# A change to a kernel

A Trainium2 kernel in raw Bass. Each change is traced through the code before it is run; then its result is given, and at the end why.

## The kernel

This version passes the check below. Parts that the changes do not touch are left out, as marked.

~~~python
from contextlib import ExitStack, contextmanager
import concourse.bass as bass
from concourse import mybir
P = 128
ALU = mybir.AluOpType
ACT = mybir.ActivationFunctionType
F32 = mybir.dt.float32
I32 = mybir.dt.int32
AX_X = mybir.AxisListType.X
WIN = 64
LAG = 2
CAPACITY_FACTOR = 1.25
# ... lines 13 to 15 left out
LN_TILES = 7
LN_BUFS = 4
MOST_FINS = 6
C_IDENT, C_TRI, C_IOTA, C_HALVES, C_ODD, C_RANK, C_SEG = 0, 128, 256, 320, 384, 448, 456
def segments_of(tiles):
    if tiles >= 90:
        last = [25, 25, 23]
        return [tiles - sum(last)] + last
    return [tiles - tiles // 2, tiles // 2]
def capacity_of(tokens, experts):
    return max(1, -int(-CAPACITY_FACTOR * tokens // experts))
def layout_of(n, e, experts):
    tiles = -(-n // P)
    edge_tiles = -(-e // P)
# ... lines 30 to 35 stand in the diff
    for c in caps:
# ... lines 37 to 43 stand in the diff
def paces_of(products, iterations):
    for pattern in ([2, 3, 3], [3, 3, 3], [4, 4, 3], [4, 4, 4]):
        paces = [2] + [pattern[j % 3] for j in range(iterations - 1)]
        if sum(paces) >= products:
            return paces
    return paces
def steps_of(tiles, seg, ffn, per_step):
    steps = [dict(agg=0), dict(agg=1)]
    node = f = k0 = place = 0
    last = len(seg) - 1
    ends = [seg[0], sum(seg[:last]), tiles]
    products, paces = [], [0] * tiles
    def plan_products(s):
        end = k0 + ffn[s] - EXTRA
        for k in range(k0, end):
            first = [("turn", k)] if k == k0 else []
            ahead = k + 2 < end
            products.append(first + [("layer1", k)] + [("rows", k + 2), ("weights1", k + 2)] * ahead)
            products.append([("turn", k + 1)] * (k + 1 < end) + [("layer2", k)] + [("weights2", k + 2)] * ahead)
    def take(it, n, s):
        n = min(n, len(products))
        if n:
            it["ops"] = [(max(0, i - n + 3) if n > 1 else 0, kind, k, buffer_of(s, last))
                         for i in range(n) for kind, k in products[i]]
            del products[:n]
    def fins(it, ready):
# ... lines 70 to 101 left out
    steps.append(dict(rank=tiles - 1, plan=last, slots=last))
    fins(steps[-1], ends[1])
    steps.append(dict(sched=last))
# ... lines 105 to 115 left out
    before = None
# ... lines 117 to 122 left out
MOVING = ("agg", "node", "rank", "fin", "done")
# ... lines 124 to 159 left out
def gnn_moe_kernel(nc, x, src_t, dst_t, w_t, w_gnn, b_gnn, gate_w, gate_b, w1, b1, w2, b2, consts, limits,
                   zeros, out, sizes):
    N, D = x.shape
    E8 = gate_w.shape[2]
    F = b1.shape[1] * b1.shape[2]
    FC = F // P
    KD = D // P
    HALF = FC // 2
# ... lines 168 to 173 stand in the diff
    NC, FINS = sizes["aggregate"], sizes["fins"]
    LATE_FINS = 2 * FINS
    WINDOWS = NC // WIN
    S = len(SEG)
    KTOT = sum(FFN)
    ROWS = BASE[-1]
    STEPS = steps_of(NT, SEG, FFN, FINS)
    TIMELINE = timeline_of(STEPS, NT)
    LN_ROWS = P * LN_TILES
    LN_FULL = N // LN_ROWS
    assert D == 2 * P and E8 == 8 and min(SEG) >= 7 and max(FFN) <= 48 and LAST_ROWS > 0
    ln_dram = nc.dram_tensor("normed", (N, D), F32).ap()
    x2_dram = nc.dram_tensor("x_after_gnn", (N, D), F32).ap()
    hbuf = nc.dram_tensor("rows_by_expert", (ROWS, D), F32).ap()
    KBUF = [0, FFN[0], sum(FFN[:-1]), KTOT]
    ybuf = [nc.dram_tensor(f"expert_outputs{g}", (max(KBUF[g + 1] - KBUF[g], 1) * P, D), F32).ap() for g in range(3)]
    with ExitStack() as ctx:
        def sb(name, shape, dt=F32):
            return ctx.enter_context(nc.sbuf_tensor(name, shape, dt))
        def psum(name, shape):
            return ctx.enter_context(nc.psum_tensor(name, shape, F32))
        def sem(name):
            return ctx.enter_context(nc.semaphore(name))
        aggT = sb("aggT", [P, KD, NC])
# ... lines 198 to 205 stand in the diff
        cst = sb("cst", [P, C_SEG + E8 * S])
        ones = sb("ones", [P, P])
        eps = sb("eps", [P, 1])
        wg_sb = sb("wg_sb", [P, KD, D])
# ... lines 210 to 215 stand in the diff
        hTs = sb("hTs", [P, KD, P])
        st6 = sb("st6", [P, 6])
        mv = sb("mv", [P, 2])
# ... lines 219 to 222 left out
        slot_i = sb("slot_i", [P, 1], I32)
        slots = sb("slots", [P, NT])
        chosen = sb("chosen", [P, NT])
        gain = sb("gain", [P, NT])
        seen = sb("seen", [P, E8])
        offs = sb("offs", [P, E8])
        WSZ = KD * F + FC * D + FC + D
        wsl = sb("wsl", [P, 2, WSZ])
        hin = sb("hin", [P, 2, D])
        hTf = sb("hTf", [P, KD, P])
        hmid = sb("hmid", [P, FC, P])
        yrow = sb("yrow", [P, 2, D])
# ... lines 235 to 241 stand in the diff
        finite = sb("finite", [P, NT])
        flag_i = sb("flag_i", [1, 2], I32)
        flag_bc = sb("flag_bc", [P, 1])
        ps_agg = psum("ps_agg", [P, 2, 512])
# ... lines 246 to 250 left out
        ident = cst[:, C_IDENT:C_IDENT + P]
        tri = cst[:, C_TRI:C_TRI + P]
        iota = cst[:, C_IOTA:C_IOTA + WIN]
        halves = cst[:, C_HALVES:C_HALVES + WIN]
        oddity = cst[:, C_ODD:C_ODD + WIN]
        rank8 = cst[:, C_RANK:C_RANK + E8]
        def w1_at(b):
            return wsl[:, b, 0:KD * F].rearrange("p (k f) -> p k f", k=KD)
        def w2_at(b):
            return wsl[:, b, KD * F:KD * F + FC * D].rearrange("p (c d) -> p c d", c=FC)
        def b1_at(b):
            return wsl[:, b, KD * F + FC * D:KD * F + FC * D + FC]
# ... lines 263 to 265 left out
        def ln_buf(u):
            return ln_space[:, u * LN_TILES * D:(u + 1) * LN_TILES * D].rearrange("p (t d) -> p t d", d=D)
        agg_flat = aggT[:, :, :].rearrange("p k c -> p (k c)")
        def yg_at(place):
# ... lines 270 to 280 stand in the diff
        s_memset = sem("s_memset")
        s_lnx = [sem(f"s_lnx{u}") for u in range(LN_BUFS)]
        s_lnmv = sem("s_lnmv")
        s_lnsd = sem("s_lnsd")
        s_lnrs = sem("s_lnrs")
        s_lny = sem("s_lny")
        s_lnst = [sem(f"s_lnst{u}") for u in range(LN_BUFS)]
# ... lines 288 to 292 left out
        s_flag = sem("s_flag")
        g_idx, g_msg, g_onehot, g_mm, g_dve = (sem(q) for q in ("g_idx", "g_msg", "g_onehot", "g_mm", "g_dve"))
        s_idx = [sem(f"s_idx{q}") for q in range(3)]
# ... lines 296 to 303 stand in the diff
            sem(q) for q in ("s_tr", "s_hTs", "s_log", "s_ls", "s_exp", "s_choice", "s_rank", "s_route", "s_scat"))
        s_slink, s_slotlink, s_ends, s_plan, s_pad, s_dummy = (
            sem(q) for q in ("s_slink", "s_slotlink", "s_ends", "s_plan", "s_pad", "s_dummy"))
# ... lines 307 to 318 left out
        def finite_col(f, r):
            return finite[0:r, bass.ds(f, 1)]
        def known(value):
            return isinstance(value, int)
        def later(value):
            return not (known(value) and value == 0)
        def hold(eng, name, semaphore, value):
            eng.wait_ge(semaphore, value)
            if not known(value):
                eng.sem_inc(s_held[name], 1)
        class Links:
            def __init__(self, eng, name, semaphore, start):
                self.eng, self.name, self.semaphore, self.start, self.n = eng, name, semaphore, start, 0
            def mark(self, instruction):
                instruction.then_inc(self.semaphore, 1)
                self.n += 1
            def wait(self):
                hold(self.eng, self.name, self.semaphore, self.start + self.n)
            def __call__(self, instruction):
                self.mark(instruction)
                self.wait()
# ... lines 340 to 346 left out
        def walk(eng, steps, sched=None, extra=None):
            used = {kind: [0] * LATE_FINS for kind in ("fin", "done")}
            for count, body, strides in TIMELINE:
# ... lines 350 to 361 left out
                with iterations(eng, count) as t:
                    here = {kind: list(of) for kind, of in used.items()}
                    for it in body:
                        at = {x: it[x] + t * strides.get(x, 0) if x in it else None for x in MOVING}
# ... lines 366 to 404 left out
        def half(k, b):
# ... lines 406 to 412 left out
        LN_TOTAL = LN_FULL + (N > LN_FULL * LN_ROWS)
# ... lines 414 to 434 left out
        def _(sp):
            sp.dma_start(dst_i, dst_t).then_inc(s_dst, 16)
            def load(b, u, again):
                if again is not None:
                    hold(sp, "sp", s_lnst[u], again)
                sp.dma_start(ln_buf(u), x[bass.ds(b * LN_ROWS, LN_ROWS), :].rearrange(
                    "(p t) d -> p t d", t=LN_TILES)).then_inc(s_lnx[u], 16)
# ... lines 442 to 464 left out
            if left % P:
                sp.dma_start(ln_buf(u)[0:left % P, left // P, :], x[N - left % P:N, :]).then_inc(s_lnx[u], 16)
# ... lines 467 to 475 left out
            def rows(k, b):
                first = sp.snap(sp.value_load(plan[0:1, bass.ds(k * 4 + 1, 1)], min_val=0, max_val=ROWS - P))
                if not (known(k) and k < 2):
                    hold(sp, "sp", s_ft, k - 1)
                sp.dma_start(hin[:, b, :], hbuf[bass.ds(first, P), :]).then_inc(s_hin[b], 16)
# ... lines 481 to 505 left out
            def load_x(n):
# ... lines 507 to 510 left out
                sp.dma_start(xt[0:r, :], x[bass.ds(n * P, r), :]).then_inc(s_xt, 16)
            def steps(a, n, m, ops, fins, done, it):
# ... lines 513 to 515 left out
                if n is not None:
                    r = rows_of(n)
                    hold(sp, "sp", s_x2, n + 1)
                    sp.dma_start(x2_dram[bass.ds(n * P, r), :], xt[0:r, :]).then_inc(s_x2st, 16)
                if fins and not later(fins[0][0]):
                    sp.wait_ge(s_x2st, 16 * NT)
                    sp.wait_ge(s_aggS, NT)
                for f, place, used in fins:
# ... lines 524 to 526 left out
                    sp.dma_start(xg_at(place)[0:r, :], x2_dram[bass.ds(f * P, r), :]).then_inc(s_xg[place], 16)
                experts_work(ops(1))
                experts_work(ops(2))
            def sched(s):
# ... lines 531 to 535 left out
                for e in range(E8):
                    row = sp.value_load(pads[0:1, s * E8 + e:s * E8 + e + 1], min_val=0, max_val=ROWS - P)
                    sp.dma_start(hbuf[bass.ds(row, P), :], zeros).then_inc(s_pad, 16)
# ... lines 539 to 549 left out
            def extra(s):
# ... lines 551 to 554 left out
                def skip():
                    for k, b in extra_tiles(s):
                        for signal, size in ((s_hin, 16), (s_w1, 32), (s_w2, 32)):
                            sp.wait_ge(signal[b], size * half(k, b))
# ... lines 559 to 564 left out
            with sp.If(redo >= 1):
                def again(f, r):
                    if later(f):
                        hold(sp, "sp", r_out, f * 16)
                    sp.dma_start(xg_at(1)[0:r, :], x2_dram[bass.ds(f * P, r), :]).then_inc(r_in, 16)
                    hold(sp, "sp", r_dve, f * LINKS_REDO + LINKS_REDO)
                    sp.dma_start(out[bass.ds(f * P, r), :], xg_at(1)[0:r, :]).then_inc(r_out, 16)
                each_row_tile(sp, again)
                sp.wait_ge(r_out, 16 * NT)
# ... lines 574 to 576 left out
        def _(pool):
            pool.memset(aggT[:, :, :], 0.0).then_inc(s_zero, 1)
# ... lines 579 to 603 left out
            def steps(a, n, m, ops, fins, done, it):
# ... lines 605 to 611 left out
                if fins and not later(fins[0][0]):
                    pool.wait_ge(s_aggS, NT)
# ... lines 614 to 650 left out
        def _(act):
# ... lines 652 to 656 left out
            def normalize(b, u, tiles):
                small = ln_small[:, u, 0:tiles, :]
                hold(act, "act", s_lnrs, b + 1)
                for t in range(tiles):
                    r = ln_rows(b, t)
                    last = nc.scalar.activation(ln_buf(u)[0:r, t, :], ln_buf(u)[0:r, t, :], ACT.Identity,
                                                bias=small[0:r, t, 9:10], scale=small[0:r, t, 8:9])
                last.then_inc(s_lny, 1)
# ... lines 665 to 673 left out
                else:
                    act.dma_start(ln_dram[bass.ds(b * LN_ROWS, LN_ROWS), :].rearrange(
                        "(p t) d -> p t d", t=LN_TILES), ln_buf(u)).then_inc(s_lnst[u], 16)
            ln_batches(act, deviation, normalize)
            def relu(k, b):
                hold(act, "act", s_w1[b], half(k, b) * 32 + 32)
                for c in range(FC):
                    if c % HALF == 0:
                        hold(act, "act", s_l1, k * 2 + c // HALF + 1)
                    ins = nc.scalar.activation(hmid[:, c, :], ps_h[:, c, :], ACT.Relu, bias=b1_at(b)[:, c:c + 1])
                    if c % HALF == HALF - 1:
                        ins.then_inc(s_relu, 1)
            def experts_work(ops, between=()):
                between = list(between)
                for kind, k, b, to in ops:
# ... lines 689 to 692 left out
                    elif kind == "layer2":
                        row = act.snap(act.value_load(plan[0:1, bass.ds(k * 4 + 2, 1)], min_val=0,
                                                      max_val=(KBUF[to + 1] - KBUF[to] - 1) * P))
                        hold(act, "act", s_y, k + 1)
                        act.dma_start(ybuf[to][bass.ds(row, P), :], yrow[:, b, :]).then_inc(s_yst[b], 16)
                check(between)
            def check(tiles):
                for f, place, used in tiles:
                    r = rows_of(f)
                    hold(act, "act", s_fin, f + 1)
                    nc.scalar.activation(junk[0:r, :], xg_at(place)[0:r, :], ACT.Copy, scale=0.0,
# ... lines 704 to 711 stand in the diff
                    hold(act, "act", s_added[2], min(n + LAG, NG) if known(n) else n + LAG)
                    if later(n):
                        hold(act, "act", s_n1, n)
                    nc.scalar.copy(aggS[:, :, :], aggT[:, :, bass.ds(n * P, P)]).then_inc(s_aggS, 1)
                if m is not None:
# ... lines 717 to 727 stand in the diff
                        hold(act, "act", s_log, n)
                    nc.scalar.copy(hTs[:, :, :], ps_tr[:, 0:D].rearrange("p (k t) -> p k t", k=KD)
                                   ).then_inc(s_hTs, 1)
                experts_work(ops(2))
            def extra(s):
                def skip():
                    act.wait_ge(s_relu, 2 * extra_tiles(s)[0][0])
                    act.sem_inc(s_relu, 2 * EXTRA)
                    for k, b in extra_tiles(s):
                        act.wait_ge(s_yst[b], 16 * half(k, b))
                        act.sem_inc(s_yst[b], 16)
                to = buffer_of(s, S - 1)
                if_needed(act, s, lambda k, b: experts_work([("layer1", k, b, to), ("layer2", k, b, to)]), skip)
            walk(act, steps, extra=extra)
        @block.tensor
# ... lines 743 to 750 stand in the diff
            pe.wait_ge(s_pre, 2)
            nc.tensor.transpose(ps_tr[0:1, 0:P], chk[:, 0:1], ident).then_inc(s_prepe, 1)
            pe.wait_ge(s_pre, 3)
            nc.tensor.matmul(ps_tr[:, P:P + 1], ones[0:1, :], chk[0:1, 2:3], start=True, stop=True
                             ).then_inc(s_prepe, 1)
            pe.wait_ge(s_flag, 1)
            fast = pe.value_load(flag_i[0:1, 0:1], min_val=0, max_val=1)
            with pe.If(fast < 1):
                with pe.Fori(0, NG) as g:
                    hold(pe, "pe", g_msg, g * (16 * G) + 16 * G)
                    with pe.Fori(0, WINDOWS) as w:
                        hold(pe, "pe", g_onehot, g * WINDOWS + w + 1)
                        for k in range(KD):
                            for j in range(G):
                                last = nc.tensor.matmul(ps_agg[:, 0, k * WIN:(k + 1) * WIN],
                                                        msg[:, j, k * P:(k + 1) * P], onehot[:, j, :],
                                                        start=j == 0, stop=j == G - 1)
                        last.then_inc(g_mm, 1)
            with pe.Else():
                pe.sem_inc(s_held["pe"], 1)
# ... lines 771 to 786 stand in the diff
                    hold(pe, "pe", s_x2, n)
                for k in range(KD):
                    last = nc.tensor.matmul(ps_x2[:, 0:D], aggS[:, k, :], wg_sb[:, k, :],
                                            start=k == 0, stop=k == KD - 1)
                last.then_inc(s_n1, 1)
            def turn_node(n):
                hold(pe, "pe", s_h, n + 1)
                if later(n):
                    hold(pe, "pe", s_route, n)
                for k in range(KD):
                    last = nc.tensor.transpose(ps_tr[:, k * P:(k + 1) * P], hrow[:, k * P:(k + 1) * P], ident)
                last.then_inc(s_tr, 1)
            def logits(n):
                hold(pe, "pe", s_hTs, n + 1)
                for k in range(KD):
                    last = nc.tensor.matmul(ps_tr[:, D:D + E8], hTs[:, k, :], gw_sb[:, k, :],
                                            start=k == 0, stop=k == KD - 1)
                last.then_inc(s_log, 1)
# ... lines 805 to 811 left out
            def turn_ffn(k, b):
# ... lines 813 to 815 left out
                for q in range(KD):
                    last = nc.tensor.transpose(ps_in[:, q * P:(q + 1) * P], hin[:, b, q * P:(q + 1) * P], ident)
                last.then_inc(s_ft, 1)
            def layer1(k, b):
                hold(pe, "pe", s_hTf, k + 1)
                hold(pe, "pe", s_w1[b], half(k, b) * 32 + 32)
                for c in range(FC):
                    for q in range(KD):
                        last = nc.tensor.matmul(ps_h[:, c, :], w1_at(b)[:, q, c * P:(c + 1) * P], hTf[:, q, :],
                                                start=q == 0, stop=q == KD - 1)
                    if c % HALF == HALF - 1:
                        last.then_inc(s_l1, 1)
            def layer2(k, b):
                hold(pe, "pe", s_w2[b], half(k, b) * 32 + 32)
                if later(k):
                    hold(pe, "pe", s_y, k)
                for c in range(FC):
                    if c % HALF == 0:
                        hold(pe, "pe", s_relu, k * 2 + c // HALF + 1)
                    last = nc.tensor.matmul(ps_y[:, 0:D], hmid[:, c, :], w2_at(b)[:, c, :],
                                            start=c == 0, stop=c == FC - 1)
                last.then_inc(s_l2, 1)
# ... lines 838 to 841 left out
            def steps(a, n, m, ops, fins, done, it):
                if a is not None:
                    sub(a, 0)
# ... lines 845 to 860 stand in the diff
                def work(k, b):
                    turn_ffn(k, b)
                    layer1(k, b)
# ... lines 864 to 872 left out
            nc.tensor.transpose(ps_tr[0:1, 0:P], fix[:, 0:1], ident).then_inc(s_redope, 1)
        @block.vector
        def _(dve):
# ... lines 876 to 878 left out
            def moments(b, u, tiles):
                small = ln_small[:, u, 0:tiles, :]
                hold(dve, "dve", s_lnx[u], ln_stores(u) if known(b) and b == LN_FULL
                     else b // LN_BUFS * 16 + 16 if known(b) else (b - u) * (16 // LN_BUFS) + 16)
                for t in range(tiles):
                    r = ln_rows(b, t)
                    last = dve.bn_stats(small[0:r, t, 0:6], ln_buf(u)[0:r, t, :])
                last.then_inc(s_lnc, 1)
                hold(dve, "dve", s_lnc, b + 1)
                for t in range(tiles):
                    r = ln_rows(b, t)
                    last = dve.bn_aggr(small[0:r, t, 6:8], small[0:r, t, 0:6])
                last.then_inc(s_lnmv, 1)
            def scales(b, u, tiles):
                link = Links(dve, "dve", s_lnl, b * 2)
                small = ln_small[:, u, 0:tiles, :]
# ... lines 895 to 899 left out
            dve.memset(ln_small[:, :, :, :], 0.0).then_inc(s_memset, 1)
            dve.wait_ge(s_memset, 3)
            link = Links(dve, "dve", sem("s_prelink"), 0)
            dve.wait_ge(s_dst, 16)
# ... lines 904 to 919 stand in the diff
            def scales_and_next(b, u, tiles):
                scales(b, u, tiles)
                if known(b):
                    if b < LN_TOTAL - 1:
                        moments(b + 1, (u + 1) % LN_BUFS, ln_tiles(b + 1))
                else:
                    moments(b + 1, (u + 1) % LN_BUFS, LN_TILES)
# ... lines 927 to 936 stand in the diff
            dve.sem_inc(s_pre, 1)
            dve.wait_ge(s_prepe, 2)
            link(dve.tensor_reduce(chk[0:1, 1:2], ps_tr[0:1, 0:P], AX_X, ALU.min))
            link(dve.tensor_scalar(chk[0:1, 2:3], chk[0:1, 1:2], 0.0, None, ALU.is_ge))
            dve.sem_inc(s_pre, 1)
            link.mark(dve.tensor_copy(flag_i[0:1, 0:1], chk[0:1, 2:3]))
            dve.wait_ge(s_prepe, 3)
            link.mark(dve.tensor_copy(flag_bc[:, :], ps_tr[:, P:P + 1]))
            link.mark(dve.memset(seen[:, :], 0.0))
            link.mark(dve.memset(hrow[:, :], 0.0))
            link.mark(dve.memset(xt[:, :], 0.0))
            link.mark(dve.tensor_copy(offs[:, :], cst[:, C_SEG:C_SEG + E8]))
            link.mark(dve.memset(finite[:, :], 0.0))
            link.wait()
            dve.sem_inc(s_flag, 1)
            dve.wait_ge(s_zero, 1)
            fast = dve.value_load(flag_i[0:1, 0:1], min_val=0, max_val=1)
# ... lines 954 to 969 stand in the diff
                        wlink(dve.tensor_tensor(
                            onehot[:, :, :], onehot[:, :, :],
                            fix[:, 32:32 + G].unsqueeze(2).to_broadcast([P, G, WIN]), ALU.mult))
                        dve.sem_inc(g_onehot, 1)
                        hold(dve, "dve", g_mm, g * WINDOWS + w + 1)
                        columns = aggT[:, :, bass.ds(w * WIN, WIN)]
                        wlink(dve.tensor_tensor(
                            columns, columns, ps_agg[:, 0, 0:KD * WIN].rearrange("p (k c) -> p k c", k=KD), ALU.add))
                        wlink(dve.tensor_scalar(at, at, -float(WIN), None, ALU.add))
# ... lines 979 to 982 left out
            def prep(a, q):
                n = SUBS[q]
                col = a * G + OFF[q]
                dve.tensor_copy(idx[:, OFF[q]:OFF[q] + n], src_sb[:, bass.ds(col, n)]).then_inc(s_idx[q], 1)
                hot = onehot[:, OFF[q]:OFF[q] + n, :]
                dve.tensor_tensor(hot, iota.unsqueeze(1).to_broadcast([P, n, WIN]),
                                  rel[:, bass.ds(col, n)].unsqueeze(2).to_broadcast([P, n, WIN]), ALU.is_equal
                                  ).then_inc(s_eq, 1)
                hold(dve, "dve", s_eq, a * 3 + q + 1)
# ... lines 992 to 1005 stand in the diff
                link(dve.tensor_tensor(xt[:, :], xt[:, :], bg_sb[:, :], ALU.add))
            def norm_a(n, link):
                hold(dve, "dve", s_n1, n + 1)
                link.mark(dve.tensor_tensor(xt[:, :], xt[:, :], ps_x2[:, 0:D], ALU.add))
# ... lines 1010 to 1014 left out
            def norm_b(n, link):
                hold(dve, "dve", s_sd, n + 1)
                link(dve.reciprocal(rs[:, :], sd[:, :]))
                if later(n):
                    hold(dve, "dve", s_scat, n * 16)
                dve.tensor_scalar(hrow[:, :], xt[:, :], mv[:, 0:1], rs[:, 0:1], ALU.subtract, ALU.mult
# ... lines 1021 to 1023 left out
            def route_a(n, link):
                hold(dve, "dve", s_log, n + 1)
                link(dve.tensor_tensor(cols8(0), ps_tr[:, D:D + E8], gb_sb[:, :], ALU.add))
                link(dve.tensor_reduce(sc[:, 0:1], cols8(0), AX_X, ALU.max))
                link.mark(dve.tensor_scalar(cols8(1), cols8(0), sc[:, 0:1], None, ALU.subtract))
# ... lines 1029 to 1051 left out
            def copy_in(k, b):
# ... lines 1053 to 1055 left out
                dve.tensor_copy(hTf[:, :, :], ps_in[:, 0:D].rearrange("p (k t) -> p k t", k=KD)).then_inc(s_hTf, 1)
            def expert_out(k, b):
# ... lines 1058 to 1061 left out
                dve.tensor_tensor(yrow[:, b, :], ps_y[:, 0:D], b2_at(b), ALU.add).then_inc(s_y, 1)
            def final_index(f, place, used):
                if later(used):
                    hold(dve, "dve", s_yg[place], used * 16)
                dve.tensor_copy(yidx[:, place:place + 1], slots[:, bass.ds(f, 1)]).then_inc(s_yidx, 1)
            def final(f, place, used):
# ... lines 1068 to 1070 left out
                dve.scalar_tensor_tensor(out=xg_at(place)[0:r, :], in0=yg_at(place)[0:r, :],
                                         scalar=gain[0:r, bass.ds(f, 1)], in1=xg_at(place)[0:r, :],
                                         op0=ALU.mult, op1=ALU.add).then_inc(s_fin, 1)
            def experts_work(ops):
                for kind, k, b, to in ops:
                    if kind == "turn":
                        copy_in(k, b)
                    elif kind == "layer2":
                        expert_out(k, b)
            def steps(a, n, m, ops, fins, done, it):
                link = Links(dve, "dve", s_nlink, n * LINKS_NODE) if n is not None else None
                pieces = planning(it["plan"]) if "plan" in it else iter(())
                for fin in fins:
                    final_index(*fin)
# ... lines 1085 to 1112 stand in the diff
            def planning(s):
                T, K, k0 = SEG[s], FFN[s], sum(FFN[:s])
                link = Links(dve, "dve", s_slink, s * LINKS_PLAN)
# ... lines 1116 to 1118 left out
                ek, stk, at, odd = (fix2[:, 48 + j * 48:48 + j * 48 + K] for j in range(4))
                segrow = cst[:, C_SEG + s * E8:C_SEG + (s + 1) * E8]
                dve.wait_ge(s_route, sum(SEG[:s + 1]))
                link(dve.tensor_tensor(rows, seen[:, :], offs[:, :], ALU.add))
                link(dve.tensor_copy(pads[0:1, s * E8:(s + 1) * E8], rows[0:1, :]))
                dve.sem_inc(s_ends, 1)
                link(dve.tensor_tensor(n8, rows, segrow, ALU.subtract))
                link(dve.tensor_scalar(n8, n8, 1.0 / P, None, ALU.mult))
                cmp = fix[:, 0:E8 * (T + 1)].rearrange("p (e q) -> p e q", e=E8)
                link(dve.tensor_tensor(cmp, io[:, 0:T + 1].unsqueeze(1).to_broadcast([P, E8, T + 1]),
                                       n8.unsqueeze(2).to_broadcast([P, E8, T + 1]), ALU.is_lt))
                link(dve.tensor_reduce(nt, cmp, AX_X, ALU.add))
                link(dve.tensor_copy(cum, nt))
                for e in range(1, E8):
                    link(dve.tensor_tensor(cum[:, e:e + 1], cum[:, e:e + 1], cum[:, e - 1:e], ALU.add))
                yield
                half_tiles = fix[:, 0:WIN]
# ... lines 1136 to 1170 left out
            def point_to_outputs(s):
# ... lines 1172 to 1179 left out
                part, step = slots[:, n0:n0 + T], fix2[:, 48:48 + T]
# ... lines 1181 to 1199 left out
            dve.wait_ge(s_checked, NT)
# ... lines 1201 to 1210 left out
            with dve.If(redo >= 1):
                def again(f, r):
# ... lines 1213 to 1215 left out
                    dve.tensor_copy(yidx[:, 0:1], slots[:, bass.ds(f, 1)]).then_inc(r_idx, 1)
# ... lines 1217 to 1228 left out
def kernel(**inputs):
    import numpy as np
    import concourse.bacc as bacc
    from concourse.bass_utils import run_bass_kernel_spmd
    x = np.ascontiguousarray(inputs["x"])
    N, D = x.shape
# ... lines 1235 to 1237 left out
    z = layout_of(N, edges, experts)
    NT, COLS, S = z["tiles"], z["columns"], len(z["seg"])
    def by_tile(a, fill):
        a = np.asarray(a)
        whole = np.full(COLS * P, fill, a.dtype)
        whole[:edges] = a
        return np.ascontiguousarray(whole.reshape(COLS, P).T)
    consts = np.zeros((P, C_SEG + experts * S), np.float32)
    consts[:, C_IDENT:C_IDENT + P] = np.eye(P)
    consts[:, C_TRI:C_TRI + P] = np.triu(np.ones((P, P)), 1)
    consts[:, C_IOTA:C_IOTA + WIN] = np.arange(WIN)
    consts[:, C_HALVES:C_HALVES + WIN] = np.arange(WIN) // 2
    consts[:, C_ODD:C_ODD + WIN] = np.arange(WIN) % 2
# ... lines 1251 to 1257 stand in the diff
        return np.ascontiguousarray(np.moveaxis(a.reshape(*lead, r // P, P, c), -3, -2))
    arrays = dict(
        x=x, src_t=by_tile(inputs["src"], 0), dst_t=by_tile(inputs["dst"], N - 1),
        w_t=by_tile(inputs["edge_weight"], 0),
        w_gnn=rows(np.asarray(inputs["L0_gnn_W"]).T, P), b_gnn=np.asarray(inputs["L0_gnn_b"]).reshape(1, D),
        gate_w=rows(inputs["L0_ffn_gate_w"], P), gate_b=np.asarray(inputs["L0_ffn_gate_b"]),
        w1=rows(inputs["L0_ffn_w1"], P),
        b1=np.ascontiguousarray(np.asarray(inputs["L0_ffn_b1"]).reshape(experts, F // P, P).transpose(0, 2, 1)),
        w2=rows(inputs["L0_ffn_w2"], P),
        b2=np.ascontiguousarray(np.broadcast_to(np.asarray(inputs["L0_ffn_b2"])[:, None, :], (experts, P, D))),
        consts=consts, limits=np.ascontiguousarray(limits), zeros=np.zeros((P, D), np.float32),
# ... lines 1269 to 1272 left out
    out = nc.dram_tensor("out_x", (N, D), F32, kind="ExternalOutput").ap()
# ... lines 1274 to 1276 left out
~~~

## The check

Each version is built for the chip and then run in the instruction-level simulator with its race detector on. The run must end, and the outputs must be finite and agree with the reference within bounds. A version can fail by a data race, a semaphore race, a deadlock, NaN or inf, wrong values, a read of memory that it has not written, or a refusal by the build. The simulator fills memory that was never written with NaN and refuses most reads of bytes that still belong to an earlier tile.

## Change 1, to the kernel above

~~~diff
--- before.py
+++ after.py
@@ -30,6 +30,7 @@
     group = -(-edge_tiles // tiles)
     third = -(-group // 3)
     subs = [third, third, group - 2 * third]
+    halves = [[-(-n // 2), n // 2] for n in subs]
     seg = segments_of(tiles)
     caps = [P * (t + 1) for t in seg]
     base = [0]
@@ -37,7 +38,7 @@
         base.append(base[-1] + (experts + 1) * c)
     columns = -(-(n + WIN) // WIN) * WIN
     fins = min(MOST_FINS, columns // (4 * P))
-    return dict(tiles=tiles, aggregate=columns, fins=fins, group=group, subs=subs, seg=seg, caps=caps, base=base,
+    return dict(tiles=tiles, aggregate=columns, fins=fins, group=group, subs=subs, halves=halves, seg=seg, caps=caps, base=base,
                 columns=(tiles + 1) * group, ffn=[t + experts - 1 for t in seg])
 def buffer_of(s, last):
     return 2 if s == last else min(s, 1)
@@ -168,6 +169,10 @@
     NT, G, SUBS, SEG, CAPS, BASE, COLS, FFN = (sizes[q] for q in (
         "tiles", "group", "subs", "seg", "caps", "base", "columns", "ffn"))
     OFF = [0, SUBS[0], SUBS[0] + SUBS[1]]
+    HALVES = sizes["halves"]
+    BASES = 2 * len(SUBS)
+    HALF_OFF = [OFF[q] + h * HALVES[q][0] for q in range(3) for h in range(2)]
+    HALF_LEN = [HALVES[q][h] for q in range(3) for h in range(2)]
     NG = NT
     LAST_ROWS = N - (NT - 1) * P
     CAP = capacity_of(N, E8)
@@ -198,8 +203,8 @@
         src_sb = sb("src_sb", [P, COLS], I32)
         rel = sb("rel", [P, COLS])
         wgt = sb("wgt", [P, COLS])
-        base_bc = sb("base_bc", [P, 3 * (NG + 1)])
-        base_i = sb("base_i", [1, 3 * (NG + 1)], I32)
+        base_bc = sb("base_bc", [P, BASES * (NG + 1)])
+        base_i = sb("base_i", [1, BASES * (NG + 1)], I32)
         msg = sb("msg", [P, G, D])
         onehot = sb("onehot", [P, G, WIN])
         idx = sb("idx", [P, G], I32)
@@ -210,6 +215,7 @@
         bg_sb = sb("bg_sb", [P, D])
         gw_sb = sb("gw_sb", [P, KD, E8])
         gb_sb = sb("gb_sb", [P, E8])
+        pairs = sb("pairs", [P, 2, D])
         aggS = sb("aggS", [P, KD, P])
         xt = sb("xt", [P, D])
         hrow = sb("hrow", [P, D])
@@ -235,7 +241,7 @@
         plan = sb("plan", [1, 4 * KTOT], I32)
         pads = sb("pads", [1, E8 * S], I32)
         more_i = sb("more_i", [1, S], I32)
-        junk = sb("junk", [P, D])
+        junk = pairs[:, 0, :]
         fix = sb("fix", [P, 2 * D])
         fix2 = sb("fix2", [P, D])
         yidx = sb("yidx", [P, LATE_FINS], I32)
@@ -270,11 +276,11 @@
             return agg_flat[:, place * D:(place + 1) * D]
         def xg_at(place):
             return agg_flat[:, (LATE_FINS + place) * D:(LATE_FINS + place + 1) * D]
-        ln_small = sb("ln_small", [P, LN_BUFS, LN_TILES, 10])
+        ln_small = fix[:, 0:LN_BUFS * LN_TILES * 10].rearrange("p (u t c) -> p u t c", u=LN_BUFS, t=LN_TILES)
         msg_flat = msg[:, :, :].rearrange("p g d -> p (g d)")
         dst_i = msg_flat[:, 0:COLS].bitcast(I32)
-        lim_sb = msg_flat[:, COLS:COLS + 3 * (NG + 1)]
-        chk = msg_flat[:, COLS + 3 * (NG + 1):COLS + 6 * (NG + 1) + 8]
+        lim_sb = msg_flat[:, COLS:COLS + BASES * (NG + 1)]
+        chk = msg_flat[:, COLS + BASES * (NG + 1):COLS + 2 * BASES * (NG + 1) + 8]
         s_const = sem("s_const")
         s_dst = sem("s_dst")
         s_edges = sem("s_edges")
@@ -296,8 +302,10 @@
         s_onehot = [sem(f"s_onehot{q}") for q in range(3)]
         s_msg = [sem(f"s_msg{q}") for q in range(3)]
         s_mm = [sem(f"s_mm{q}") for q in range(3)]
+        s_pair, s_turned = sem("s_pair"), sem("s_turned")
         s_added = [sem(f"s_added{q}") for q in range(3)]
         s_eq = sem("s_eq")
+        s_half = sem("s_half")
         s_aggS, s_n1, s_xt, s_x2, s_x2st = (sem(q) for q in ("s_aggS", "s_n1", "s_xt", "s_x2", "s_x2st"))
         s_nlink, s_mv, s_sd, s_h = (sem(q) for q in ("s_nlink", "s_mv", "s_sd", "s_h"))
         s_tr, s_hTs, s_log, s_ls, s_exp, s_choice, s_rank, s_route, s_scat = (
@@ -704,8 +712,15 @@
                                          accum_out=finite_col(f, r)).then_inc(s_checked, 1)
                     hold(act, "act", s_checked, f + 1)
                     act.dma_start(out[bass.ds(f * P, r), :], xg_at(place)[0:r, :]).then_inc(s_out[place], 16)
+            def pair_out(a, q):
+                hold(act, "act", s_mm[q], a * 2 + 2)
+                if q == 2:
+                    hold(act, "act", s_turned, a * 3 + 1)
+                elif later(a):
+                    hold(act, "act", s_turned, a * 3 + q - 1)
+                nc.scalar.copy(pairs[:, q % 2, :], ps_agg[:, q % 2, 0:D]).then_inc(s_pair, 1)
             def steps(a, n, m, ops, fins, done, it):
-                if n is None and m is None:
+                if n is None and m is None and a is None:
                     experts_work(ops(0) + ops(1) + ops(2), done)
                     return
                 if n is not None:
@@ -717,11 +732,17 @@
                     hold(act, "act", s_ls, m + 1)
                     nc.scalar.activation(rt[:, 2 * E8:3 * E8], rt[:, E8:2 * E8], ACT.Exp,
                                          accum_out=sc[:, 1:2]).then_inc(s_exp, 1)
+                if a is not None:
+                    pair_out(a, 0)
                 experts_work(ops(0))
                 if n is not None:
                     hold(act, "act", s_mv, n + 1)
                     nc.scalar.activation(sd[:, :], mv[:, 1:2], ACT.Sqrt, bias=eps[:, 0:1]).then_inc(s_sd, 1)
+                if a is not None:
+                    pair_out(a, 1)
                 experts_work(ops(1))
+                if a is not None:
+                    pair_out(a, 2)
                 if n is not None:
                     hold(act, "act", s_tr, n + 1)
                     if later(n):
@@ -743,8 +764,8 @@
         def _(pe):
             pe.wait_ge(s_memset, 2)
             pe.wait_ge(s_pre, 1)
-            for q in range(3):
-                firsts = rel[0:1, OFF[q]:OFF[q] + NG * G + 1:G]
+            for q in range(BASES):
+                firsts = rel[0:1, HALF_OFF[q]:HALF_OFF[q] + NG * G + 1:G]
                 last = nc.tensor.matmul(ps_h[:, q, 0:NG + 1], ones[0:1, :], firsts, start=True, stop=True)
             last.then_inc(s_prepe, 1)
             pe.wait_ge(s_const, 80)
@@ -771,16 +792,25 @@
             def sub(a, q):
                 hold(pe, "pe", s_msg[q], a * (16 * SUBS[q]) + 16 * SUBS[q])
                 hold(pe, "pe", s_onehot[q], a + 1)
+                for i in range(HALVES[q][0]):
+                    for h in range(2):
+                        if i < HALVES[q][h]:
+                            j = HALF_OFF[2 * q + h] + i
+                            ins = nc.tensor.matmul(ps_agg[h * WIN:(h + 1) * WIN, q % 2, 0:D],
+                                                   onehot[:, j, :], msg[:, j, :],
+                                                   start=i == 0, stop=i == HALVES[q][h] - 1)
+                            if i == HALVES[q][h] - 1:
+                                ins.then_inc(s_mm[q], 1)
+            def turn_pair(a, q):
+                hold(pe, "pe", s_pair, a * 3 + q + 1)
                 if q == 2:
                     hold(pe, "pe", s_added[0], a + 1)
                 elif later(a):
                     hold(pe, "pe", s_added[2 - q], a)
                 for k in range(KD):
-                    for j in range(OFF[q], OFF[q] + SUBS[q]):
-                        last = nc.tensor.matmul(ps_agg[:, q % 2, k * WIN:(k + 1) * WIN],
-                                                msg[:, j, k * P:(k + 1) * P], onehot[:, j, :],
-                                                start=j == OFF[q], stop=j == OFF[q] + SUBS[q] - 1)
-                last.then_inc(s_mm[q], 1)
+                    last = nc.tensor.transpose(ps_agg[:, q % 2, D + k * P:D + (k + 1) * P],
+                                               pairs[:, q % 2, k * P:(k + 1) * P], ident)
+                last.then_inc(s_turned, 1)
             def gnn(n):
                 hold(pe, "pe", s_aggS, n + 1)
                 if later(n):
@@ -845,16 +875,21 @@
                 if m is not None:
                     ranks(m)
                 experts_work(ops(0))
+                if a is not None:
+                    turn_pair(a, 0)
                 if n is not None:
                     gnn(n)
                 if a is not None:
                     sub(a, 1)
                 experts_work(ops(1))
                 if a is not None:
+                    turn_pair(a, 1)
                     sub(a, 2)
                 if n is not None:
                     turn_node(n)
                 experts_work(ops(2))
+                if a is not None:
+                    turn_pair(a, 2)
                 if n is not None:
                     logits(n)
             def extra(s):
@@ -904,16 +939,16 @@
             link(dve.tensor_copy(rel[:, :], dst_i))
             dve.sem_inc(s_pre, 1)
             dve.wait_ge(s_prepe, 1)
-            firsts = base_bc[:, :].rearrange("p (g q) -> p g q", q=3)
-            for q in range(3):
+            firsts = base_bc[:, :].rearrange("p (g q) -> p g q", q=BASES)
+            for q in range(BASES):
                 link.mark(dve.tensor_copy(firsts[:, :, q], ps_h[:, q, 0:NG + 1]))
             link.wait()
             link.mark(dve.tensor_copy(base_i[0:1, :], base_bc[0:1, :]))
             rel3 = rel[:, :].rearrange("p (g j) -> p g j", j=G)
-            for q in range(3):
-                part = rel3[:, :, OFF[q]:OFF[q] + SUBS[q]]
-                link.mark(dve.tensor_tensor(part, part, firsts[:, :, q:q + 1].to_broadcast([P, NG + 1, SUBS[q]]),
-                                            ALU.subtract))
+            for q in range(BASES):
+                part = rel3[:, :, HALF_OFF[q]:HALF_OFF[q] + HALF_LEN[q]]
+                link.mark(dve.tensor_tensor(part, part, firsts[:, :, q:q + 1].to_broadcast(
+                    [P, NG + 1, HALF_LEN[q]]), ALU.subtract))
             def first_moments(b, u, tiles):
                 if known(b) and b == 0:
                     moments(b, u, tiles)
@@ -927,10 +962,10 @@
             ln_batches(dve, first_moments, scales_and_next)
             dve.wait_ge(s_const, 80)
             dve.wait_ge(s_edges, 48)
-            link(dve.tensor_tensor(chk[:, 8:8 + 3 * (NG + 1)], base_bc[:, :], lim_sb, ALU.subtract))
+            link(dve.tensor_tensor(chk[:, 8:8 + BASES * (NG + 1)], base_bc[:, :], lim_sb, ALU.subtract))
             link.mark(dve.tensor_reduce(chk[:, 3:4], rel[:, :], AX_X, ALU.min))
             link.mark(dve.tensor_reduce(chk[:, 4:5], rel[:, :], AX_X, ALU.max))
-            link(dve.tensor_reduce(chk[:, 5:6], chk[:, 8:8 + 3 * (NG + 1)], AX_X, ALU.min))
+            link(dve.tensor_reduce(chk[:, 5:6], chk[:, 8:8 + BASES * (NG + 1)], AX_X, ALU.min))
             link(dve.tensor_scalar(chk[:, 4:5], chk[:, 4:5], -1.0, float(WIN - 1), ALU.mult, ALU.add))
             link(dve.tensor_tensor(chk[:, 3:4], chk[:, 3:4], chk[:, 4:5], ALU.min))
             link(dve.tensor_tensor(chk[:, 0:1], chk[:, 3:4], chk[:, 5:6], ALU.min))
@@ -954,16 +989,17 @@
             with dve.If(fast < 1):
                 at = fix[:, 0:G]
                 with dve.Fori(0, NG) as g:
-                    glink = Links(dve, "dve", g_dve, g * (5 + 4 * WINDOWS))
+                    glink = Links(dve, "dve", g_dve, g * (2 + BASES + 4 * WINDOWS))
                     glink(dve.tensor_copy(idx[:, :], src_sb[:, bass.ds(g * G, G)]))
                     dve.sem_inc(g_idx, 1)
-                    for q in range(3):
+                    for q in range(BASES):
+                        at_q = at[:, HALF_OFF[q]:HALF_OFF[q] + HALF_LEN[q]]
                         glink.mark(dve.tensor_tensor(
-                            at[:, OFF[q]:OFF[q] + SUBS[q]], rel[:, bass.ds(g * G + OFF[q], SUBS[q])],
-                            base_bc[:, bass.ds(g * 3 + q, 1)].to_broadcast([P, SUBS[q]]), ALU.add))
+                            at_q, rel[:, bass.ds(g * G + HALF_OFF[q], HALF_LEN[q])],
+                            base_bc[:, bass.ds(g * BASES + q, 1)].to_broadcast([P, HALF_LEN[q]]), ALU.add))
                     glink(dve.tensor_copy(fix[:, 32:32 + G], wgt[:, bass.ds(g * G, G)]))
                     with dve.Fori(0, WINDOWS) as w:
-                        wlink = Links(dve, "dve", g_dve, g * (5 + 4 * WINDOWS) + w * 4 + 5)
+                        wlink = Links(dve, "dve", g_dve, g * (2 + BASES + 4 * WINDOWS) + w * 4 + 2 + BASES)
                         wlink(dve.tensor_tensor(
                             onehot[:, :, :], iota.unsqueeze(1).to_broadcast([P, G, WIN]),
                             at.unsqueeze(2).to_broadcast([P, G, WIN]), ALU.is_equal))
@@ -992,14 +1028,21 @@
                 dve.tensor_tensor(hot, hot, wgt[:, bass.ds(col, n)].unsqueeze(2).to_broadcast([P, n, WIN]),
                                   ALU.mult).then_inc(s_onehot[q], 1)
             def sub(a, q):
-                first = dve.snap(dve.value_load(base_i[0:1, bass.ds(a * 3 + q, 1)], min_val=0, max_val=N - 1))
-                hold(dve, "dve", s_mm[q], a + 1)
-                prev, val = (2, a) if q == 0 else (q - 1, a + 1)
-                if not (known(a) and a == 0 and q == 0):
-                    hold(dve, "dve", s_added[prev], val)
-                columns = aggT[:, :, bass.ds(first, WIN)]
-                dve.tensor_tensor(columns, columns, ps_agg[:, q % 2, 0:KD * WIN].rearrange("p (k c) -> p k c", k=KD), ALU.add
-                                  ).then_inc(s_added[q], 1)
+                for h in range(2):
+                    first = dve.snap(dve.value_load(base_i[0:1, bass.ds(a * BASES + 2 * q + h, 1)],
+                                                    min_val=0, max_val=N - 1))
+                    if h == 0:
+                        hold(dve, "dve", s_turned, a * 3 + q + 1)
+                        prev, val = (2, a) if q == 0 else (q - 1, a + 1)
+                        if not (known(a) and a == 0 and q == 0):
+                            hold(dve, "dve", s_added[prev], val)
+                    else:
+                        hold(dve, "dve", s_half, a * 3 + q + 1)
+                    columns = aggT[:, :, bass.ds(first, WIN)]
+                    half = ps_agg[:, q % 2, D:2 * D].rearrange("p (k c) -> p k c", k=KD)[:, :, h * WIN:(h + 1) * WIN]
+                    dve.tensor_tensor(columns, columns, half, ALU.add).then_inc(s_added[q] if h else s_half, 1)
+            def next_prep(a, q):
+                hold(dve, "dve", s_mm[q], a * 2 + 2)
                 prep(a + 1, q)
             def bias(n, link):
                 hold(dve, "dve", s_xt, n * 16 + 16)
@@ -1085,28 +1128,34 @@
                 for tile in done:
                     final(*tile)
                 if a is not None:
-                    sub(a, 0)
+                    next_prep(a, 0)
                 if m is not None:
                     route_b(m, Links(dve, "dve", s_nlink, m * LINKS_NODE + LINKS_NODE - LINKS_RANK))
                 if n is not None:
                     bias(n, link)
                 next(pieces, None)
                 experts_work(ops(0))
+                if a is not None:
+                    sub(a, 0)
                 if n is not None:
                     norm_a(n, link)
                 if a is not None:
-                    sub(a, 1)
+                    next_prep(a, 1)
                 next(pieces, None)
                 experts_work(ops(1))
+                if a is not None:
+                    sub(a, 1)
                 if n is not None:
                     norm_b(n, link)
                 if a is not None:
-                    sub(a, 2)
+                    next_prep(a, 2)
                 for _ in pieces:
                     pass
                 if "slots" in it:
                     point_to_outputs(it["slots"])
                 experts_work(ops(2))
+                if a is not None:
+                    sub(a, 2)
                 if n is not None:
                     route_a(n, link)
                     assert link.n == LINKS_NODE - LINKS_RANK, link.n
@@ -1251,7 +1300,8 @@
     consts[:, C_RANK:C_RANK + experts] = experts - np.arange(experts)
     for s in range(S):
         consts[:, C_SEG + s * experts:C_SEG + (s + 1) * experts] = z["base"][s] + z["caps"][s] * np.arange(experts)
-    limits = np.broadcast_to(np.repeat(P * (np.arange(NT + 1) - 1), 3).astype(np.float32), (P, 3 * (NT + 1)))
+    bases = 2 * len(z["subs"])
+    limits = np.broadcast_to(np.repeat(P * (np.arange(NT + 1) - 1), bases).astype(np.float32), (P, bases * (NT + 1)))
     def rows(a, chunk):
         a = np.asarray(a)
         *lead, r, c = a.shape
~~~

### Trace

1. The hunks in order.
- `layout_of` adds `halves`; the kernel adds `BASES` = 6, `HALF_OFF` and `HALF_LEN`.
- `base_bc` and `base_i` grow to 6*(NG+1) columns.
- New SBUF `pairs` [P,2,D]; `junk` becomes `pairs[:, 0, :]`; `ln_small` becomes `fix` columns 0..279; `lim_sb` and `chk` inside `msg` grow.
- New semaphores `s_pair`, `s_turned`, `s_half`; `s_mm[q]` now rises by 2 per use.
- ACT gains `pair_out`, which copies columns 0:D of a `ps_agg` bank to `pairs`.
- PE `sub` now writes [64 rows, D] per half into columns 0:D. New `turn_pair` transposes into columns D:2D of the same bank and takes over the `s_added` waits.
- DVE bases are computed for six halves; `sub` adds two windows; `next_prep` is split off. The fallback loop and host limits use six bases.

2. Halves and layout. With subs such as [6,6,4], halves are [3,3],[3,3],[2,2] and `HALF_OFF` = 0,3,6,9,12,14. These tile G without a gap. `rel[0:1, HALF_OFF[q]:HALF_OFF[q] + NG*G + 1:G]` yields NG+1 items. `ps_h[:, q, ...]` for q up to 5 needs FC at least 6; F is not printed. `chk` starts at COLS+6(NG+1), after `lim_sb`, and its use 8..8+6(NG+1) ends exactly at its length. The fallback link count is 1+6+1 = 8 = 2+BASES, so it agrees.

3. Is the math right? Each half computes onehot^T @ msg, [64, D], at partitions 0:64 or 64:128. `pair_out` copies all 128 rows, so `pairs` holds no unwritten rows. The transpose of `pairs[:, k*P:(k+1)*P]` is [feature, window row]. DVE slices columns h*64..h*64+63 for each k. The indices match aggT's [P, KD, col].

4. Accumulation flags. The two halves are interleaved in one bank, each with its own `start`. By the Trainium skill's PSUM page, `start` clears bits only in the quadrants written: 0-1 for h=0 and 2-3 for h=1. They do not disturb each other. The transposes come after both groups have stopped, so clearing bits is harmless.

5. `s_mm` counts. Use a gives 2 increments, and waits use a*2+2: 2 at a=0, 4 at a=1, matching. Pool's waits before refilling `msg` are left out. DVE's `next_prep` does wait a*2+2 before it writes `idx` and `onehot`, so those two are safe.

6. WAR on `pairs`. Slot 0 is read by `turn_pair(a,0)` and `turn_pair(a,2)`. `pair_out(a,0)` waits `s_turned` >= 3a-1, but the last reader, `turn_pair(a-1,2)`, makes it 3a. Is this one short? It also waits `s_mm[0]` >= 2a+2, from matmuls issued after that transpose. The skill's TensorE page says MATMULs complete in program order, so this closes. Slot 1 waits 3a and needs 3a-1. Slot 0 at q=2 waits 3a+1, exactly `turn_pair(a,0)`.

7. Does `junk` clobber a live pair? `check` runs from `experts_work(..., done)` only where a, n and m are all None. The aggS copies on ACT have waited `s_added[2]` up to NG by then, after the last turn. That closes it for the printed use.

8. Deadlock. Middle trip: DVE `next_prep(a,0)` needs PE `sub(a,0)`. ACT `pair_out(a,0)` needs the same and releases `turn_pair(a,0)`, then DVE `sub(a,0)`, then `norm_a`, `s_mv`, ACT Sqrt, `pair_out(a,1)`, `turn_pair(a,1)`. PE `sub(a,1)` precedes that turn. `turn_pair(a,2)` needs `pair_out(a,2)`, which ACT issues before its `s_tr` wait. No cycle appears.

9. `ln_small` over `fix`. ACT's last `normalize` reads `small[..., 8:10]`. Before its fallback writes to `fix[:, 0:G]`, the printed DVE waits (`s_const`, `s_edges`, `s_prepe`, `s_zero`) do not include ACT's `s_lny`. That is a possible race when `fast < 1`. On the fast path the first printed `fix` use is in `planning`, which waits `s_route` and so is long after LN. Whether the check takes the fallback is not shown.

10. PSUM bank ownership. The removed code held `s_added[0] >= a+1` (q=2) or `s_added[2-q] >= a` before the matmuls. This wait now stands only in `turn_pair`. `sub(a, q)` waits `s_msg[q]` and `s_onehot[q]` alone. Can its matmuls meet a DVE read of the same bank?

11. Trip a=0, no node work: PE runs sub(0,0) bank 0, turn_pair(0,0) bank 0, sub(0,1) bank 1, turn_pair(0,1), sub(0,2) bank 0. DVE `sub(0,0)` starts once `s_turned` >= 1 and reads `ps_agg[:, 0, D:2*D]` twice. Before sub(0,2), PE waits `s_pair` >= 2, which ACT gives after `s_mm[1]` >= 2. Neither comes from DVE's read. `s_onehot[2]` >= 1 belongs to an earlier prep. Nothing orders the pair.

12. Could a middle trip be closed by node work? For sub(a,2) it is: ACT waits `s_mv`, which DVE raises in `norm_a` after `sub(a,0)`. Now the boundary: PE `turn_pair(a,2)`, perhaps `logits(n)`, then `sub(a+1,0)` writing bank 0. DVE `sub(a,2)` waits `s_turned` >= 3a+3 and then reads bank 0. `logits` waits `s_hTs`, from ACT after `s_tr`, which follows `norm_b`, earlier than DVE `sub(a,2)`. `s_onehot[0]` >= a+2 came from `next_prep(a,0)`, also earlier. So the read and the matmuls are released by nearly the same event, on every trip. For a=0 to 1 the same holds without `logits`.

13. Are disjoint columns enough? The matmuls write floats 0..255 and DVE reads 256..511, so no byte overlaps. The bank is 512 floats, and the matmuls cover all four quadrants. The skill's PSUM page says two engines in one bank and quadrant collide even at disjoint columns, and asks for a guard per bank. `pair_out(a+1,0)` reading bank 0 beside DVE `sub(a,2)` has the same exposure.

14. Weighing. Arithmetic, counts and WAR on `pairs` hold. The fallback overlap on `fix` depends on the input. The bank 0 conflict between PE `sub(a+1,0)` and DVE `sub(a,2)`, and at a=0 between `sub(0,2)` and DVE `sub(0,0)`, is unordered on the ordinary path and is met in the first groups. The forecast is a race report of the PSUM bank kind; the doubt is whether disjoint columns in one bank are reported.

Verdict before the run: it fails with a data race (chance of passing: 32 in 100).

### Result

The version failed with a data race.

~~~text
PsumBankConflict: PSUM bank conflict (core 0): PE WRITE(ps_agg) and the earlier DVE READ(ps_agg) both use PSUM bank 0, partitions 0-31, and nothing orders them: the earlier instruction is DVE instruction #272 and engine PE is only synchronized with DVE instructions through #267.
Prior Instruction I-18515 : DVE TensorTensor out=[dt.float32@aggT_set:R[DVE_tmp_18518][[25216, 128], [12608, 2], [1, 64]]] in=[dt.float32@aggT_set:R[DVE_tmp_18518][[25216, 128], [12608, 2], [1, 64]], dt.float32@ps_agg_set+320:[[1024, 128], [128, 2], [1, 64]]] op=AluOpType.add  update:S[s_added0]++1
Current Instruction I-13411 :  PE Matmult wait:S[s_onehot2]>=1 out=[dt.float32@ps_agg_set:[[1024, 64], [1, 256]]] in=[dt.float32@msg_set+3072:[[4352, 128], [1, 256]], dt.float32@onehot_set+768:[[1088, 128], [1, 64]]] start_tensor_calc=True stop_tensor_calc=False tile_size=(128, 64) tile_position=(0, 0) 
~~~

## Trying a fix

Steps 10, 11 and 13 found it: `ps_agg_set+320` updating `s_added0` is the second read in DVE `sub(0, 0)`, and `s_onehot2` with `msg_set+3072` is PE `sub(0, 2)`. The `s_added` waits must precede the matmuls, for every q, which also guards `pair_out`.

~~~diff
--- before.py
+++ after.py
@@ -793,4 +793,8 @@
                 hold(pe, "pe", s_msg[q], a * (16 * SUBS[q]) + 16 * SUBS[q])
                 hold(pe, "pe", s_onehot[q], a + 1)
+                if q == 2:
+                    hold(pe, "pe", s_added[0], a + 1)
+                elif later(a):
+                    hold(pe, "pe", s_added[2 - q], a)
                 for i in range(HALVES[q][0]):
                     for h in range(2):
@@ -804,8 +808,4 @@
             def turn_pair(a, q):
                 hold(pe, "pe", s_pair, a * 3 + q + 1)
-                if q == 2:
-                    hold(pe, "pe", s_added[0], a + 1)
-                elif later(a):
-                    hold(pe, "pe", s_added[2 - q], a)
                 for k in range(KD):
                     last = nc.tensor.transpose(ps_agg[:, q % 2, D + k * P:D + (k + 1) * P],
~~~

Every bank refill now follows its last DVE read; `pair_out` and `turn_pair` inherit that order through `s_mm` and `s_pair`. The number of holds is unchanged. No cycle appears: DVE `sub(a, 0)` needs only `turn_pair(a, 0)`, and `sub(a - 1, 2)` needs `turn_pair(a - 1, 2)`, both issued before the waiting matmuls. Hidden risks remain in left-out Pool waits, in `junk`, and in `ln_small` over `fix` on the fallback. A pass is likely. Chance of passing: 80 in 100.

The patched version passed the check.

The pass confirms that the moved waits end the reported conflict and let the run finish; the patched version was not run on a chip. It cures the fault: a bank's next matmuls, and the PE work queued behind them, no longer overlap DVE's last read. "DVE `sub(a, 0)` needs only `turn_pair(a, 0)`" is too narrow: it also holds `s_added[prev]`, and printed work stands before it, none behind the waiting matmuls. The printed lines do not settle whether the fallback's reuse of `fix` needs a wait.

## Why change 1 failed

The rule is on the Trainium skill's PSUM page: two engines in one bank and quadrant collide even at disjoint columns, so the guard goes by bank. Before the change these waits stood in `sub`, ahead of its matmuls. On a chip an overlap in time raises `PSUM_COLLISION` and can corrupt the read; this was not run.

The trace in hindsight. The forecast before the run was right. Step 11 decided it and names the reported pair; step 13 supplies the bank rule, and the report settles the doubt about disjoint columns.

One sentence is too wide: step 13 gives `pair_out(a+1,0)` the same exposure without a limit. On a trip with node work ACT first holds `s_added[2]` at `n + LAG`. If n runs two trips behind a, as the two opening aggregate-only steps suggest, that wait already covers DVE's `sub(a,2)`, and the exposure stands only from a=0 to 1. The forecast does not rest on it.

Step 2's sizes were an example; the message gives G = 4352/256 = 17, hence subs [6,6,5] and `HALF_OFF` 0,3,6,9,12,15.

Step 12's boundary pair, `sub(a+1,0)` against DVE `sub(a,2)`, is likely real but was not reported. Its `s_mv` argument rests on a left-out increment, and it does not weigh PE's `s_msg[0]` wait, whose increments are left out too. The patched version orders that pair with `s_added[2 - q]`.

Step 9 does not count the columns. The message's row of 12608 `aggT` columns per `k` puts N between 12481 and 12544, which makes 14 batches. The last one, b = 13, uses u = 1, that is `fix` columns 70 to 139. The printed fallback writes are `fix[:, 0:G]` and `fix[:, 32:32 + G]`, columns 0 to 16 and 32 to 48, all in u = 0, so at this size they do not meet ACT's last `normalize`. Columns of u = 0 were last read for batch 12. Whether DVE's wait for batch 13's deviation orders that read rests on left-out lines. At a size whose last batch uses u = 0 the step's race is possible, and `dve.wait_ge(s_lny, LN_TOTAL)` before `with dve.If(fast < 1):` would order it. The step's fast-path claim rests partly on left-out lines, and no run shows that race.

To carry over. When a change adds a second region to a PSUM bank and moves a wait to that region's writer, check that every engine's first access to the bank still waits for the other engine's last one in the same quadrants, even where the columns are disjoint.
